# A change to a kernel

A Trainium2 kernel in raw Bass. Each change is traced through the code before it is run; then its result is given, and at the end why.

## The inputs

From the reference program:

~~~python
kernel_name = 'mk_recurrent_d1_jaxref_r4_1ce301'
~~~

The reference program's inputs, by name, type and shape:

~~~text
L0_attn_x: float32 [2, 2048, 256]
L0_attn_W_qkv: float32 [768, 256]
L0_attn_W_proj: float32 [256, 256]
L0_attn_b_proj: float32 [256]
L0_attn_ln_gamma: float32 [256]
L0_attn_ln_beta: float32 [256]
L0_attn_spatial_centers: float32 [256, 2]
L0_ffn_wqkv: float32 [2, 256, 1536]
L0_ffn_q_scale: float32 [2, 64]
L0_ffn_k_scale: float32 [2, 64]
L0_ffn_wo: float32 [2, 512, 256]
L0_ffn_ln_g: float32 [2, 256]
L0_ffn_ln_b: float32 [2, 256]
L0_ffn_w1: float32 [2, 256, 1364]
L0_ffn_b1: float32 [2, 1364]
L0_ffn_w2: float32 [2, 682, 256]
L0_ffn_b2: float32 [2, 256]
~~~

## The kernel

This version passes the check below. Parts that the changes do not touch are left out, as marked.

~~~python
from contextlib import ExitStack
import numpy as np
import concourse.bass as bass
from concourse import mybir
P = 128
F32 = mybir.dt.float32
BF16 = mybir.dt.bfloat16
ALU = mybir.AluOpType
ACT = mybir.ActivationFunctionType
AX = mybir.AxisListType
RMAX = bass.bass_isa.ReduceOp.max
BANK = 512
B, N, D = 2, 2048, 256
T = B * N
HEADS, HD = 16, 16
# ... lines 16 to 18 left out
CHUNK = 512
NCHUNK = T // CHUNK
JT = CHUNK // P
NMB = 2 * D // P
QC = N // CHUNK
KB = N // P
STEPS = B * QC * KB
GROUPS = B * QC
# ... lines 27 to 31 left out
LEAD = KB + 5
MSTEP = 13
PRING = 16
SRING = 3
ST_USES = STEPS + GROUPS
PAIRS = STEPS // 2
PV_USES = KB // 4 * 2
PVH = GROUPS * PV_USES
VW = 32
LAYERS = 2
WINDOW = 128
NWIN = N // WINDOW
LH, LD = 8, 64
INNER = LH * LD
PAIR = P // LD
NPAIR = LH // PAIR
# ... lines 48 to 53 left out
ITEMS = LAYERS * B
# ... lines 55 to 58 left out
HALF = CHUNK // 2
SUMS_STEP = 6
FIRST_STEP = 9
def build(nc, x, wqkT, wvT, wpT, b_proj, gamma, beta, centers, centersT, wqkv, qk_gain, qk_gain_swapped, rotary,
          wo, ln_gain, ln_bias, w1, b1, w2, b2, out):
    xT_dram = nc.dram_tensor("xT_scratch", (2, P, T), F32, kind="Internal").ap()
    q_dram = nc.dram_tensor("q_parts", (HEADS, PARTS * HD, T), BF16, kind="Internal").ap()
    k_dram = nc.dram_tensor("k_parts", (HEADS, PARTS * HD, T), BF16, kind="Internal").ap()
    res_dram = nc.dram_tensor("res_scratch", (T, D), F32, kind="Internal").ap()
    acc_dram = nc.dram_tensor("acc_scratch", (B, HEADS, P, N), F32, kind="Internal").ap()
    with ExitStack() as top:
        def sem(name):
            return top.enter_context(nc.semaphore(name))
# ... lines 72 to 76 left out
        wqkv_sb = keep("wqkv_sb", [P, LAYERS, 2, 3 * INNER], F32)
        w1_sb = keep("w1_sb", [P, LAYERS, 2, 2 * HB * HP], F32)
        w2_sb = keep("w2_sb", [HP, LAYERS, HB, D], F32)
        wp_sb = keep("wp_sb", [P, 2, D], F32)
        b1_sb = keep("b1_sb", [HP, LAYERS, 2 * HB], F32)
        b2_sb = keep("b2_sb", [P, LAYERS, 2], F32)
        lng_sb = keep("lng_sb", [P, LAYERS, 2], F32)
        lnb_sb = keep("lnb_sb", [P, LAYERS, 2], F32)
        gains = keep("gains", [P, LAYERS, 4, LD], F32)
# ... lines 86 to 104 left out
        xnT = phase1.enter_context(nc.sbuf_tensor("xnT", [P, 2, 2, CHUNK], F32))
# ... lines 106 to 110 left out
        rest = phase1.enter_context(nc.sbuf_tensor("rest", [P, NMB, CHUNK], F32))
        parts = phase1.enter_context(nc.sbuf_tensor("parts", [P, NMB, PARTS, CHUNK], BF16))
        phase1.close()
        q_aug = sb("q_aug", [P, B, N], BF16)
        k_aug = sb("k_aug", [P, B, N], BF16)
        v_cur = sb("v_cur", [P, B, KB, VW], F32)
        probs = sb("probs", [P, PRING, CHUNK], F32)
        acc_sb = sb("acc_sb", [P, CHUNK], F32)
        pair_max = sb("pair_max", [P, QC, 2], F32)
        row_max = sb("row_max", [P, QC], F32)
        shift = sb("shift", [P, QC, SHIFT_ROWS], BF16)
# ... lines 122 to 125 left out
        tables = fb("tables", [P, 4, LD])
        tab = fb("tab", [P, LAYERS, 4, LD])
# ... lines 128 to 131 left out
        xT = fb("xT", [P, LAYERS, B, 2, 1 + WINDOW])
        x1T = fb("x1T", [P, LAYERS, B, 2, 1 + WINDOW])
        kT = fb("kT", [P, LAYERS, B, NPAIR, 2 * WINDOW])
        vw = fb("vw", [P, LAYERS, B, 2, INNER])
# ... lines 136 to 161 left out
        wo_sb = fb("wo_sb", [P, LAYERS, NPAIR, D])
# ... lines 163 to 193 left out
        aug_loaded = [sem(f"aug_loaded{b}") for b in range(B)]
        v_copied = sem("v_copied")
        st_ready = sem("st_ready")
        smax_ready = sem("smax_ready")
        smax_read = sem("smax_read")
        max_step = sem("max_step")
        shift_ready = sem("shift_ready")
        shift_saved = sem("shift_saved")
        prob_ready = sem("prob_ready")
        bias_done = sem("bias_done")
        pv_done = sem("pv_done")
        acc_saved = sem("acc_saved")
        acc_stored = sem("acc_stored")
        phase1_end = sem("phase1_end")
# ... lines 208 to 213 stand in the diff
        final_in = [sem(f"final_in{b}") for b in range(B)]
        qk_ready = sem("qk_ready")
        v_ready = sem("v_ready")
        squares_done = sem("squares_done")
        norm_sums = sem("norm_sums")
        inv_norms = sem("inv_norms")
        q_crossed = sem("q_crossed")
        k_crossed = sem("k_crossed")
        k_added = sem("k_added")
        q_turned = sem("q_turned")
        k_turned = sem("k_turned")
        qT_done = sem("qT_done")
# ... lines 226 to 276 left out
        def parts_of(k):
            return (k // B) % LAYERS, k % B
# ... lines 279 to 286 left out
            return range(first, first + LH // 2)
        def is_final(k):
            return k % ITEMS >= ITEMS - B
        def final_of(i, k):
            return i * B + k % B
        def items(engine):
            yield 0, 0, True
            with engine.Fori(0, NWIN - 1) as i:
                for k in range(1, ITEMS + 1):
                    yield i, k, True
            for k in range(1, ITEMS):
                yield NWIN - 1, k, k < ITEMS - 1
# ... lines 299 to 310 stand in the diff
            sp.dma_start(wv_sb[:], wvT.rearrange("(k p) e -> p k e", p=P)).then_inc(consts_in, 16)
            sp.dma_start(gamma_sb[:], gamma.partition_broadcast(P)).then_inc(consts_in, 16)
            sp.dma_start(beta_sb[:], beta.partition_broadcast(P)).then_inc(consts_in, 16)
            sp.dma_start(bproj_sb[:], b_proj.partition_broadcast(P)).then_inc(consts_in, 16)
            sp.dma_start(crow[:], centersT.partition_broadcast(P)).then_inc(dist_in, 16)
            sp.dma_start(ccol[1:P, 0, :], centers[0:P - 1, :]).then_inc(dist_in, 16)
            sp.dma_start(ccol[0:1, 0, :], centers[0:1, :]).then_inc(dist_in, 16)
            sp.dma_start(ccol[:, 1, :], centers[P - 1:2 * P - 1, :]).then_inc(dist_in, 16)
            sp.dma_start(ccol[:, 2, :], centers[PTS - 1, :].partition_broadcast(P)).then_inc(dist_in, 16)
            xv = x.rearrange("b (c j p) d -> (b c) p j d", p=P, j=JT)
            def load(c, half):
                sp.dma_start(x_in[:, half], xv[c]).then_inc(x_loaded[half], 16)
            load(0, 0)
            load(1, 1)
            for u in range(2):
                nc.sync.sem_inc(xT_stored[u], 16)
            for mb in range(NMB):
                nc.sync.sem_inc(parts_stored[mb], 16 * PARTS)
            nc.sync.sem_inc(res_stored, 16)
            with nc.sync.Fori(0, NCHUNK // 2) as it:
                for u in range(2):
                    c = it * 2 + u
                    after_next = nc.sync.snap((c + 2) % NCHUNK)
                    token = nc.sync.snap(c * CHUNK)
                    sp.wait_ge(xn_ready, c + 1)
                    sp.dma_start(x_in[:, u], xv[bass.ds(after_next, 1)][0]).then_inc(x_loaded[u], 16)
                    sp.wait_ge(part3, c * NMB + 1)
                    sp.wait_ge(xnT_ready, c + 2)
                    sp.dma_start(xT_dram[:, :, bass.ds(token, CHUNK)].rearrange("k p t -> p k t"),
                                 xnT[:, u]).then_inc(xT_stored[u], 16)
                    for mb in range(NMB):
# ... lines 342 to 344 left out
                        dst = (q_dram if mb < 2 else k_dram)[heads:heads + P // HD, :, bass.ds(token, CHUNK)]
# ... lines 346 to 349 left out
                    sp.dma_start(res_dram[bass.ds(token, CHUNK), :].rearrange("(j p) d -> p j d", p=P),
# ... lines 351 to 358 left out
            nc.sync.sem_inc(phase1_end, 1)
            sp.wait_ge(phase1_end, 5)
            def load_aug(h, b):
                for dram, aug, first, single in ((q_dram, q_aug, 0, 0), (k_dram, k_aug, 1, 2)):
                    src = dram[bass.ds(h, 1), :, b * N:(b + 1) * N][0]
                    for row, part, n in ((0, first, 2), (2, single, 1), (3, 0, 3)):
                        sp.dma_start(aug[row * HD:(row + n) * HD, b, :],
                                     src[part * HD:(part + n) * HD]).then_inc(aug_loaded[b], 16)
            load_aug(0, 0)
            sp.dma_start(wqkv_sb[:], wqkv.rearrange("l (k p) e -> p l k e", p=P)).then_inc(ff_weights, 16)
            sp.dma_start(w1_sb[:], w1.rearrange("l (k p) e -> p l k e", p=P)).then_inc(ff_weights, 16)
            sp.dma_start(w2_sb[:], w2.rearrange("l (j p) e -> p l j e", p=HP)).then_inc(ff_weights, 16)
            sp.dma_start(wp_sb[:], wpT.rearrange("(k p) e -> p k e", p=P)).then_inc(ff_weights, 16)
            sp.dma_start(b1_sb[:], b1).then_inc(ff_weights, 16)
            sp.dma_start(b2_sb[:], b2).then_inc(ff_weights, 16)
            sp.dma_start(lng_sb[:], ln_gain).then_inc(ff_weights, 16)
            sp.dma_start(lnb_sb[:], ln_bias).then_inc(ff_weights, 16)
            for k, src in ((0, qk_gain), (1, qk_gain_swapped)):
                for l in range(LAYERS):
                    sp.dma_start(gains[:, l, k::2, :], src[l].partition_broadcast(P)).then_inc(ff_weights, 16)
# ... lines 379 to 407 stand in the diff
                    src = src.rearrange("h (g s d) t -> h g s d t", g=4, s=2)
                    for s_ in range(2):
                        for g in range(4):
                            sp.dma_start(heads_win[:, b, s_, f, g, :], src[:, g, s_]).then_inc(heads_in[b], 16)
            def load_finals(i):
                for b in range(B):
                    sp.wait_ge(result_stored[b], i * 16 + 16)
                    sp.dma_start(x_win[:, b], x[b, bass.ds(i * WINDOW, WINDOW), :]).then_inc(final_in[b], 16)
                    sp.dma_start(res_win[:, b], res_dram[bass.ds(i * WINDOW + b * N, WINDOW), :]).then_inc(final_in[b], 16)
            def store(i, b):
# ... lines 418 to 426 stand in the diff
                after = nc.sync.snap(i + 1)
                later = nc.sync.snap((i + 2) % NWIN)
                load_finals(i)
                for b in range(B):
                    sp.wait_ge(x_carried, at(i, b) + ITEMS)
                    load_window(after, b)
                for b in range(B):
                    sp.wait_ge(heads_ready, i * B + (b + 1))
                    load_heads(after, b)
                    if b == B - 1:
                        sp.wait_ge(tab_ready, i * LAYERS + 2 * LAYERS)
                        sp.dma_start(tables[:], rotary[bass.ds(later, 1)][0]).then_inc(tables_in, 16)
# ... lines 439 to 442 left out
            for b in range(B):
                sp.wait_ge(result_stored[b], 16 * (NWIN + 1))
                sp.wait_ge(final_in[b], 32 * NWIN)
                sp.wait_ge(x_window[b], 16 * NWIN)
                sp.wait_ge(heads_in[b], 16 * 16 * NWIN)
            sp.wait_ge(tables_in, 16 * (NWIN + 1))
        @block.gpsimd
        def _(pool):
# ... lines 451 to 458 left out
            with nc.gpsimd.Fori(0, NCHUNK) as c:
# ... lines 460 to 465 left out
                nc.gpsimd.tensor_tensor(xn2[:], xn2[:], gamma_sb[:].unsqueeze(1).to_broadcast([P, JT, D]),
                                        ALU.mult).then_inc(res_step, 1)
# ... lines 468 to 470 left out
            nc.gpsimd.sem_inc(phase1_end, 1)
# ... lines 472 to 475 left out
            pool.wait_ge(v_copied, 2)
            pool.wait_ge(v_saved, NCHUNK + 1)
            pool.wait_ge(bias_ready, 1)
            with nc.gpsimd.Fori(0, HEADS) as h:
                pool.wait_ge(pv_done, h * PVH + 1)
                for b in range(B):
                    nc.gpsimd.tensor_copy(v_cur[:, b, :, 0:HD],
                                          v_all[:, b * KB:(b + 1) * KB, bass.ds(h * HD, HD)]).then_inc(v_copied, 1)
                    for kb in range(3):
                        step = b * QC * KB + kb
                        pool.wait_ge(prob_ready, h * STEPS + (step + 2))
                        rows = P if kb < 2 else 1
# ... lines 488 to 497 stand in the diff
            nc.gpsimd.memset(half_power[:], -0.5).then_inc(ff_const, 1)
            nc.gpsimd.memset(one[:], 1.0).then_inc(ff_const, 1)
# ... lines 500 to 523 stand in the diff
                pool.wait_ge(norm_sums, at(i, k, 4 - n, 4))
                nc.gpsimd.tensor_tensor(norm, norm, half_power[:], ALU.pow).then_inc(inv_norms, 1)
            def carry_keys(i, k):
                l, b = parts_of(k)
                pool.wait_ge(scores_done, at(i, k, 2, 2))
                move(kT[:, l, b, :, 0:WINDOW], kT[:, l, b, :, WINDOW:]).then_inc(k_carried, 1)
            def widen_sums(i, k):
                b = k % B
                pool.wait_ge(inv_rows, at(i, k))
                nc.gpsimd.tensor_tensor(oT[:, b].rearrange("p j (r d) -> p (j r) d", d=LD),
                                        row_sums[:, b].unsqueeze(2).to_broadcast([P, LH, LD]),
                                        one[:].unsqueeze(1).to_broadcast([P, LH, LD]), ALU.mult).then_inc(widened, 1)
            def invert_deviation(i, k):
# ... lines 537 to 540 left out
            def carry_inputs(i, k):
                l, b = parts_of(k)
                pool.wait_ge(x1_ready, at(i, k))
                move(xT[:, l, b, :, 0:1], xT[:, l, b, :, WINDOW:]).then_inc(x_carried, 1)
            def carry_values(i, k):
                l, b = parts_of(k)
                pool.wait_ge(o_done, at(i, k))
                move(vw[:, l, b, 0], vw[:, l, b, 1]).then_inc(v_carried, 1)
# ... lines 549 to 552 left out
            def next_table(i, k):
                pool.wait_ge(k_crossed, at(i, k + 1))
                pool.wait_ge(tables_in, i * 16 + (16 * (k // ITEMS) + 32))
                rotary_table(k // B % LAYERS)
# ... lines 557 to 563 left out
                pool.wait_ge(heads_step, f + 1)
                nc.gpsimd.tensor_tensor(parts4[:, :, 0], parts4[:, :, 0], parts4[:, :, 1], ALU.add
                                        ).then_inc(heads_added, 1)
            def gate_branch(i, k):
                b, f = k % B, final_of(i, k)
                pool.wait_ge(tanh_done, f + 1)
                nc.gpsimd.tensor_tensor(silu[:, b], silu[:, b], one[:].to_broadcast([P, D]), ALU.add
                                        ).then_inc(result_step, 1)
                pool.wait_ge(y_kept, f + (1 + B))
                pool.wait_ge(result_step, f * 3 + 1)
                nc.gpsimd.tensor_tensor(silu[:, b], silu[:, b], y_tok[:, b], ALU.mult).then_inc(result_step, 1)
                pool.wait_ge(sum_ready, f + (1 + B))
                pool.wait_ge(result_step, f * 3 + 2)
# ... lines 577 to 585 stand in the diff
            for i, k, more in items(nc.gpsimd):
                widen_sums(i, k)
                if more:
                    invert_norms(i, k + 1, 1)
                invert_deviation(i, k)
                carry_inputs(i, k)
                if more:
                    invert_norms(i, k + 1, 0)
                if not is_final(k):
                    add_heads(i, k)
                carry_hidden(i, k)
                carry_values(i, k)
                if k > 0 and is_final(k - 1):
# ... lines 599 to 608 left out
        def _(act):
            act.wait_ge(dist_step, 5)
            nc.scalar.activation(dist[:], dist[:], ACT.Sqrt).then_inc(dist_sqrt, 1)
            nc.scalar.sem_inc(xnT_ready, 1)
            nc.scalar.sem_inc(v_saved, 1)
# ... lines 614 to 621 left out
            with nc.scalar.Fori(0, NCHUNK // 2) as it:
                for u in range(2):
# ... lines 624 to 637 left out
                    nc.scalar.copy(v_all[:, bass.ds(it * (2 * JT) + u * JT, JT), :],
                                   banks[:, 6:8, :].rearrange("p a (j d) -> p (a j) d", d=D)).then_inc(v_saved, 1)
            act.wait_ge(v_saved, NCHUNK + 1)
            nc.scalar.sem_inc(phase1_end, 1)
            act.wait_ge(phase1_end, 5)
            act.wait_ge(dist_scale, 1)
            nc.scalar.activation(bias_exp[:], dist[:], ACT.Exp, scale=dmax[:, 4:5]).then_inc(dist_exp, 1)
            def save_shift(group, use):
                b, qc = (group // QC) % B, group % QC
                nc.scalar.copy(q_aug[TERM_ROWS:AUG, b, qc * CHUNK:(qc + 1) * CHUNK],
                               banks[TERM_ROWS:AUG, use % SRING, 0:CHUNK // 2].bitcast(BF16)).then_inc(shift_saved, 1)
            def save_sums(h, group):
                act.wait_ge(pv_done, h * PVH + ((group + 1) * PV_USES + 1))
                act.wait_ge(acc_stored, (h * GROUPS + group) * 16 + 16)
                nc.scalar.copy(acc_sb[:], banks[:, 3, :]).then_inc(acc_saved, 1)
            nc.scalar.sem_inc(prob_ready, 1)
# ... lines 654 to 678 stand in the diff
                b = k % B
                act.wait_ge(qk_ready, at(i, k, n + 1, 2))
                nc.scalar.activation(squares[:, b, n], banks[:, lanes(b) + n, :], ACT.Square).then_inc(squares_done, 1)
            def keep_v(i, k):
                l, b = parts_of(k)
                act.wait_ge(v_ready, at(i, k))
                act.wait_ge(v_carried, at(i, k))
                nc.scalar.copy(vw[:, l, b, 1], banks[:, lanes(b) + 2, :]).then_inc(v_kept, 1)
            def keep_q(i, k):
                b = k % B
                act.wait_ge(qT_done, at(i, k))
                nc.scalar.copy(qT[:, b], banks[:, lanes(b) + 3, :]).then_inc(qT_kept, 1)
            def keep_k(i, k):
# ... lines 692 to 694 left out
                nc.scalar.copy(kT[:, l, b, :, WINDOW:],
# ... lines 696 to 765 left out
        def _(dve):
            dve.wait_ge(dist_in, 16 * 5)
            for kb in range(3):
                nc.vector.tensor_scalar(dist[:, kb, :], crow[:, 0, :], ccol[:, kb, 0:1], None, ALU.subtract)
                last = nc.vector.tensor_scalar(dtmp[:, kb, :], crow[:, 1, :], ccol[:, kb, 1:2], None, ALU.subtract)
            last.then_inc(dist_step, 1)
            dve.wait_ge(dist_step, 1)
            nc.vector.tensor_tensor(dist[:], dist[:], dist[:], ALU.mult).then_inc(dist_step, 1)
            nc.vector.tensor_tensor(dtmp[:], dtmp[:], dtmp[:], ALU.mult).then_inc(dist_step, 1)
# ... lines 775 to 780 left out
            nc.vector.tensor_scalar(dmax[:, 3:4], dmax[:, 1:2], DIST_MIN, -BIAS_STRENGTH, ALU.is_gt,
                                    ALU.mult).then_inc(dist_step, 1)
# ... lines 783 to 785 left out
            nc.vector.tensor_tensor(dmax[:, 4:5], dmax[:, 5:6], dmax[:, 3:4], ALU.mult).then_inc(dist_scale, 1)
            def layer_norm(c, n, src, dst, done):
# ... lines 788 to 795 left out
                nc.vector.tensor_tensor(between[:], between[:], between[:], ALU.mult)
                nc.vector.tensor_scalar(mv[:, n, :, 0], total[:, :, 0], 0.5, None, ALU.mult).then_inc(ln_dve[n], 1)
                dve.wait_ge(ln_dve[n], c * 5 + (3))
                nc.vector.scalar_tensor_tensor(between[:], between[:], D / 4.0, total[:, :, 1], ALU.mult,
                                               ALU.add).then_inc(ln_dve[n], 1)
                dve.wait_ge(ln_dve[n], c * 5 + (4))
                nc.vector.tensor_scalar(mv[:, n, :, 1], between[:], 1.0 / D, LN_EPS, ALU.mult, ALU.add
# ... lines 803 to 806 left out
                for j in range(JT):
                    last = nc.vector.tensor_scalar(dst[:, j, :], src[:, j, :], mv[:, n, j, 0:1], rstd[:, n, j:j + 1],
                                                   ALU.subtract, ALU.mult)
                last.then_inc(done, 1)
            nc.vector.sem_inc(rest_ready, NMB)
# ... lines 812 to 815 left out
            with nc.vector.Fori(0, NCHUNK // 2) as it:
# ... lines 817 to 830 left out
            nc.vector.sem_inc(phase1_end, 1)
# ... lines 832 to 837 left out
            def max_pair(before, t):
                q, half = (t // 2) % QC, t % 2
                dve.wait_ge(smax_ready, before + (t + 1))
                nc.vector.tensor_reduce(pair_max[:, q, half:half + 1], banks[:, 4 + 2 * (t % 2):6 + 2 * (t % 2), :],
                                        AX.XY, ALU.max).then_inc(smax_read, 1)
            def split_max(before, group):
                dve.wait_ge(smax_read, before * (PAIRS // GROUPS) + (group + 1) * (PAIRS // GROUPS) + 2)
                if group > 0:
                    dve.wait_ge(shift_saved, before + group)
                nc.vector.tensor_tensor(row_max[:], pair_max[:, :, 0], pair_max[:, :, 1], ALU.max).then_inc(max_step, 1)
                dve.wait_ge(max_step, before * 2 + (2 * group + 1))
                nc.vector.tensor_copy(shift[:, :, 0], row_max[:]).then_inc(max_step, 1)
                dve.wait_ge(max_step, before * 2 + (2 * group + 2))
                nc.vector.tensor_tensor(shift[:, :, 1], row_max[:], shift[:, :, 0], ALU.subtract).then_inc(shift_ready, 1)
            nc.vector.sem_inc(smax_read, 2)
            for t in range(PAIRS // GROUPS):
                max_pair(0, t)
# ... lines 855 to 872 stand in the diff
            H2 = LD // 2
            def cross(i, k, n, crossed_done):
                l, b = parts_of(k)
                if n == 0:
                    dve.wait_ge(tab_ready, i * LAYERS + (LAYERS * (k // ITEMS) + l + 1))
                dve.wait_ge(qk_ready, at(i, k, n + 1, 2))
                qk = banks[:, lanes(b) + n, :].rearrange("p (h d) -> p h d", d=LD)
                cos, sin = tab[:, l, 2 * n, :], tab[:, l, 2 * n + 1, :]
                cr = crossed[:, b, n].rearrange("p (h d) -> p h d", d=LD)
                nc.vector.tensor_tensor(turned[:, b, n].rearrange("p (h d) -> p h d", d=LD), qk,
                                        cos.unsqueeze(1).to_broadcast([P, LH, LD]), ALU.mult)
                for half in range(2):
                    o = slice(half * H2, (half + 1) * H2)
                    s_ = slice((1 - half) * H2, (2 - half) * H2)
                    last = nc.vector.tensor_tensor(cr[:, :, o], qk[:, :, s_],
                                                   sin[:, o].unsqueeze(1).to_broadcast([P, LH, H2]), ALU.mult)
# ... lines 889 to 893 left out
            def turn_k(i, k):
# ... lines 895 to 900 left out
                nc.vector.tensor_tensor(t8, t8, norms[:, b, LH:].unsqueeze(2).to_broadcast([P, LH, LD]),
                                        ALU.mult).then_inc(k_turned, 1)
# ... lines 903 to 908 left out
            def bound_norms(i, k, n):
# ... lines 910 to 912 left out
                nc.vector.tensor_scalar(norm, norm, NORM_MIN * NORM_MIN, 1.0 if n else QK_SCALE ** -2, ALU.max,
                                        ALU.mult).then_inc(norm_sums, 1)
            def largest(i, k, n):
# ... lines 916 to 920 left out
                nc.vector.sem_inc(scores_seen, 1)
# ... lines 922 to 931 left out
            def scale_o(i, k):
# ... lines 933 to 935 left out
                nc.vector.tensor_tensor(oT[:, b], banks[:, lanes(b), :].rearrange("p (j t) -> p j t", t=WINDOW),
                                        oT[:, b], ALU.mult).then_inc(o_kept, 1)
            def add_attention(i, k):
# ... lines 939 to 941 left out
                nc.vector.tensor_tensor(x1T[:, l, b, :, 1:], banks[:, lanes(b) + 1, 0:D]
                                        .rearrange("p (f t) -> p f t", t=WINDOW), xT[:, l, b, :, 1:],
                                        ALU.add).then_inc(x1_ready, 1)
            def normalise(i, k):
# ... lines 946 to 950 left out
                nc.vector.sem_inc(stats_seen, 1)
# ... lines 952 to 955 left out
                nc.vector.tensor_scalar(hn[:, b], h_tok, fmv[:, b, 0:1], fmv[:, b, 1:2],
                                        ALU.subtract, ALU.mult).then_inc(hn_ready, 1)
            def gate(i, k, part):
# ... lines 959 to 961 left out
                for j in range(4 * part, min(4 * part + 4, HB)):
                    last = nc.vector.scalar_tensor_tensor(
                        uT[:, b, j], banks[0:HP, lanes(b) + 2 + j // 4, (j % 4) * P:(j % 4 + 1) * P],
                        b1_sb[:, l, j:j + 1], gated[:, b, j], ALU.add, ALU.mult)
                last.then_inc(u_ready, 1)
            def add_hidden(i, k):
                l, b = parts_of(k)
                dve.wait_ge(w2_done, at(i, k))
                if l < LAYERS - 1:
                    dve.wait_ge(x_carried, at(i, k + B))
                    dst = xT[:, l + 1, b, :, 1:]
# ... lines 973 to 984 left out
            def scale_heads(i, k):
# ... lines 986 to 988 left out
                nc.vector.tensor_tensor(heads_T[:, b], heads_win[:, b, 0, :, 0, :], heads_win[:, b, 1, :, 0, :],
                                        ALU.mult).then_inc(heads_ready, 1)
# ... lines 991 to 1035 left out
        def _(pe):
            pe.wait_ge(pool_const, 2)
            pe.wait_ge(consts_in, 16 * NCONST)
            nc.tensor.sem_inc(xT_done, 1)
            nc.tensor.sem_inc(v_done, 1)
# ... lines 1041 to 1048 left out
            with nc.tensor.Fori(0, NCHUNK // 2) as it:
# ... lines 1050 to 1068 left out
            nc.tensor.sem_inc(phase1_end, 1)
            pe.wait_ge(phase1_end, 5)
            pe.wait_ge(dve_const, 1)
            def max_tile(before, t):
                pair, b, q, kq = t // 2, (t // (QC * KB)) % B, (t // (N // BANK)) % KB, t % (N // BANK)
                if t % 2 == 0:
                    pe.wait_ge(smax_read, before + (pair + 1))
                for m in range(0, P, CT):
                    last = nc.tensor.matmul(banks[m:m + CT, 4 + t % 4, :],
                                            q_aug[0:TERM_ROWS, b, q * P + m:q * P + m + CT],
                                            k_aug[0:TERM_ROWS, b, kq * BANK:(kq + 1) * BANK], start=True, stop=True)
                if t % 2 == 1:
                    last.then_inc(smax_ready, 1)
            def bank_free(h, first_step, use):
                first_use = use_of(first_step)
                if use < first_use + SRING:
                    pe.wait_ge(prob_ready, h * STEPS + (first_step + 1))
                    return
                group, kb = divmod(use - SRING, KB + 1)
                if kb == MSTEP + 1:
                    pe.wait_ge(shift_saved, h * GROUPS + (group + 2))
                else:
                    pe.wait_ge(prob_ready, h * STEPS + (group * KB + kb - (kb > MSTEP) + 2))
            def shift_rows(h, first_step, group, use):
                pe.wait_ge(shift_ready, h * GROUPS + (group + 1))
                bank_free(h, first_step, use)
                for j in range(JT):
                    last = nc.tensor.transpose(
                        banks[TERM_ROWS:AUG, (use - use_of(first_step)) % SRING, j * P // 2:(j + 1) * P // 2].bitcast(BF16),
                        shift[:, j, :], identb[:])
                last.then_inc(st_ready, 1)
            def scores_to_exp(h, first_step, step):
                group, kb, use = step // KB, step % KB, use_of(step)
                b, qc = (group // QC) % B, group % QC
                if kb == 0:
                    pe.wait_ge(shift_saved, h * GROUPS + (group + 1))
                    if group == QC:
                        pe.wait_ge(dve_const, 2)
                bank_free(h, first_step, use)
                for m in range(0, P, CT):
                    last = nc.tensor.matmul(banks[m:m + CT, (use - use_of(first_step)) % SRING, :],
                                            k_aug[0:AUG, b, kb * P + m:kb * P + m + CT],
                                            q_aug[0:AUG, b, qc * CHUNK:(qc + 1) * CHUNK], start=True, stop=True)
                last.then_inc(st_ready, 1)
            def weighted(h, group, first, half):
                b = group // QC
                if first == 0 and half == 0:
                    pe.wait_ge(acc_saved, h * GROUPS + (group + 1))
                    pe.wait_ge(v_copied, h * 2 + (3 + b))
                if half == 0:
                    if group % QC == 0 and first == 0:
                        pe.wait_ge(bias_done, h * 6 + (b * 3 + 3))
                    pe.wait_ge(prob_ready, h * STEPS + (group * KB + first + 5))
                cols = slice(half * HALF, (half + 1) * HALF)
                for g in range(4):
                    last = nc.tensor.matmul(banks[CT * g:CT * g + VW, 3, cols], v_cur[:, b, first + g, :],
                                            probs[:, (group * KB + first + g) % PRING, cols],
                                            start=(first == 0 and half == 0), stop=(first == KB - 4),
                                            skip_group_check=True)
                last.then_inc(pv_done, 1)
            nc.tensor.sem_inc(pv_done, 1)
            pe.wait_ge(aug_loaded[0], 16 * 6)
            for t in range(KB):
                max_tile(0, t)
# ... lines 1133 to 1162 stand in the diff
                if n == 0:
                    if l == 0:
                        pe.wait_ge(x_window[b], i * 16 + (16 * (k // ITEMS) + 16))
                    pe.wait_ge(x2_ready, at(i, k))
                for f in range(2):
                    last = nc.tensor.matmul(banks[:, lanes(b) + n, :], xT[:, l, b, f, 1 - f:1 - f + WINDOW],
                                            wqkv_sb[:, l, f, n * INNER:(n + 1) * INNER],
                                            start=(f == 0), stop=(f == 1))
                last.then_inc(qk_ready, 1)
            def project_v(i, k):
                l, b = parts_of(k)
                if l == 0:
                    pe.wait_ge(y_kept, final_of(i, k) + (B * (k // ITEMS) + 1))
                for f in range(2):
                    last = nc.tensor.matmul(banks[:, lanes(b) + 2, :], xT[:, l, b, f, 1 - f:1 - f + WINDOW],
# ... lines 1178 to 1181 left out
                pe.wait_ge(q_turned, at(i, k))
                if l == 0:
                    pe.wait_ge(sum_ready, final_of(i, k) + (B * (k // ITEMS) + 1))
                for j in range(NPAIR):
                    last = nc.tensor.transpose(banks[:, lanes(b) + 3, j * P:(j + 1) * P],
                                               turned[:, b, 0, j * P:(j + 1) * P], ident[:])
                last.then_inc(qT_done, 1)
            def transpose_k(i, k):
                b = k % B
                pe.wait_ge(k_turned, at(i, k))
                for j in range(NPAIR):
                    last = nc.tensor.transpose(banks[:, lanes(b), j * P:(j + 1) * P],
                                               turned[:, b, 1, j * P:(j + 1) * P], ident[:])
# ... lines 1195 to 1200 stand in the diff
                    pe.wait_ge(qT_kept, at(i, k))
                for j in range(NPAIR // 2):
                    for r in range(PAIR):
                        p = places(n)[j + r * (NPAIR // 2)]
                        rows = slice(r * LD, (r + 1) * LD)
                        col = (p % 2) * 2 * WINDOW
                        last = nc.tensor.matmul(banks[:, lanes(b) + p // 2, col:col + 2 * WINDOW],
                                                qT[rows, b, head_at(p) // 2, :], kT[rows, l, b, head_at(p) // 2, :],
                                                start=True, stop=True)
                last.then_inc(scores_done, 1)
            def transpose_probs(i, k, n):
                b = k % B
                pe.wait_ge(exp_done, at(i, k, n + 1, 2))
                for p in places(n):
                    for c in range(2):
                        col = ((p % 2) * 2 + c) * P
                        last = nc.tensor.transpose(banks[:, lanes(b) + p // 2, col:col + P],
                                                   masked[:, b, p, c * P:(c + 1) * P], ident[:])
                last.then_inc(pT_done, 1)
            def spread_sums(i, k):
                b = k % B
                pe.wait_ge(widened, at(i, k))
                pe.wait_ge(pT_kept, at(i, k, 2, 2))
                for j in range(NPAIR):
                    last = nc.tensor.transpose(banks[:, lanes(b) + 2, j * P:(j + 1) * P],
                                               oT[:, b, j, :], ident[:])
# ... lines 1227 to 1232 stand in the diff
                            hh = j * PAIR + r
                            last = nc.tensor.matmul(banks[r * LD:(r + 1) * LD, lanes(b), j * P:(j + 1) * P],
                                                    vw[:, l, b, c, hh * LD:(hh + 1) * LD], pT[:, b, place(hh), c, :],
                                                    start=(c == 0), stop=(c == 1))
# ... lines 1237 to 1242 stand in the diff
                        last = nc.tensor.matmul(banks[:, lanes(b) + 1, f * P:(f + 1) * P],
                                                wo_sb[:, l, j, f * P:(f + 1) * P], oT[:, b, j, :],
                                                start=(j == 0), stop=(j == NPAIR - 1))
                last.then_inc(wo_done, 1)
            def transpose_h(i, k):
                l, b = parts_of(k)
                pe.wait_ge(x1_ready, at(i, k))
                for f in range(2):
                    last = nc.tensor.transpose(banks[:, lanes(b) + 3, f * P:(f + 1) * P],
                                               x1T[:, l, b, f, 1 - f:1 - f + WINDOW], ident[:])
                last.then_inc(h_done, 1)
            def transpose_normed(i, k):
# ... lines 1255 to 1295 left out
            nc.tensor.sem_inc(proj_done, B)
# ... lines 1297 to 1330 left out
_INS = {
# ... lines 1332 to 1343 left out
    "rotary": lambda i: rotary_tables(),
    "wo": lambda i: i["L0_ffn_wo"],
# ... lines 1346 to 1352 left out
def rotary_tables():
    half = np.arange(0, LD, 2, dtype=np.float32)
    inv_freq = (np.float32(1.0) / np.float32(10000.0) ** (half / np.float32(LD))).astype(np.float32)
    t = np.arange(N, dtype=np.float32)
    freqs = np.concatenate([t[:, None] * inv_freq] * 2, axis=-1)
    base = (half + np.float32(0.4 * LD)) / np.float32(1.4 * LD)
    power = (t - np.float32(N // 2)) / np.float32(WINDOW // 2)
# ... lines 1360 to 1364 left out
    return np.ascontiguousarray(tabs.reshape(NWIN, WINDOW, 4, LD), dtype=np.float32)
# ... lines 1366 to 1374 left out
def kernel(**inputs):
# ... lines 1376 to 1385 left out
    out = nc.dram_tensor("out_0", (B, N, D), F32, kind="ExternalOutput").ap()
# ... lines 1387 to 1389 left out
~~~

## The check

Each version is built for the chip and then run in the instruction-level simulator with its race detector on. The run must end, and the outputs must be finite and agree with the reference within bounds. A version can fail by a data race, a semaphore race, a deadlock, NaN or inf, wrong values, a read of memory that it has not written, or a refusal by the build. The simulator fills memory that was never written with NaN and refuses most reads of bytes that still belong to an earlier tile.

## Change 1, to the kernel above

~~~diff
--- before.py
+++ after.py
@@ -208,6 +208,9 @@
         phase2_end = sem("phase2_end")
         ff_weights = sem("ff_weights")
         ff_const = sem("ff_const")
+        k_zeroed = sem("k_zeroed")
+        v_zeroed = sem("v_zeroed")
+        wo_in = sem("wo_in")
         tab_ready = sem("tab_ready")
         tables_in = sem("tables_in")
         x_window = [sem(f"x_window{b}") for b in range(B)]
@@ -299,12 +302,13 @@
         def use_of(step):
             return step + (step + KB - MSTEP - 1) // KB
         def turns(engine):
-            yield 0, range(FIRST_STEP)
-            with engine.Fori(0, HEADS) as h:
-                yield h, range(FIRST_STEP, FIRST_STEP + STEPS)
+            yield 0, range(FIRST_STEP), False
+            with engine.Fori(0, HEADS - 1) as h:
+                yield h, range(FIRST_STEP, FIRST_STEP + STEPS), False
+            yield HEADS - 1, range(FIRST_STEP, STEPS + SUMS_STEP + 1), True
         block = top.enter_context(nc.Block())
         NCONST = 5
-        FF_WEIGHTS = 16 * 13
+        FF_WEIGHTS = 16 * 12
         @block.sync
         def _(sp):
             sp.dma_start(wqk_sb[:], wqkT.rearrange("(k p) e -> p k e", p=P)).then_inc(consts_in, 16)
@@ -379,29 +383,37 @@
             nc.sync.sem_inc(acc_stored, 16)
             sp.wait_ge(st_ready, 1)
             load_aug(0, 1)
-            with nc.sync.Fori(0, HEADS) as h:
-                next_head = nc.sync.snap((h + 1) % HEADS)
+            def store_sums(h, group):
+                b, qc = group // QC, group % QC
+                sp.wait_ge(acc_saved, h * GROUPS + (group + 2))
+                sp.dma_start(acc_dram[b, bass.ds(h, 1), :, qc * CHUNK:(qc + 1) * CHUNK][0], acc_sb[:]
+                             ).then_inc(acc_stored, 16)
+            def load_window(w, b):
+                sp.dma_start(xT[:, 0, b, :, 1:], xT_dram[:, :, bass.ds(w * WINDOW + b * N, WINDOW)]
+                             .rearrange("k p t -> p k t")).then_inc(x_window[b], 16)
+            with nc.sync.Fori(0, HEADS - 1) as h:
+                next_head = nc.sync.snap(h + 1)
                 for group in range(GROUPS):
-                    b, qc = group // QC, group % QC
                     if group == QC - 1:
                         sp.wait_ge(st_ready, h * ST_USES + (STEPS // 2 + GROUPS // 2 + 1))
                         load_aug(next_head, 0)
                     if group == GROUPS - 1:
                         sp.wait_ge(st_ready, h * ST_USES + (ST_USES + 1))
                         load_aug(next_head, 1)
-                    sp.wait_ge(acc_saved, h * GROUPS + (group + 2))
-                    sp.dma_start(acc_dram[b, bass.ds(h, 1), :, qc * CHUNK:(qc + 1) * CHUNK][0], acc_sb[:]
-                                 ).then_inc(acc_stored, 16)
+                    store_sums(h, group)
+            for group in range(GROUPS):
+                store_sums(HEADS - 1, group)
+                if group == QC - 1:
+                    for b in range(B):
+                        load_window(0, b)
+                    sp.dma_start(tables[:], rotary[0]).then_inc(tables_in, 16)
             for b in range(B):
-                sp.wait_ge(aug_loaded[b], 16 * 6 * (HEADS + 1))
+                sp.wait_ge(aug_loaded[b], 16 * 6 * HEADS)
             sp.wait_ge(acc_stored, 16 * HEADS * GROUPS + 16)
             sp.wait_ge(phase2_end, 4)
-            sp.dma_start(wo_sb[:], wo.rearrange("l (k p) e -> p l k e", p=P)).then_inc(ff_weights, 16)
+            sp.dma_start(wo_sb[:], wo.rearrange("l (k p) e -> p l k e", p=P)).then_inc(wo_in, 16)
             for b in range(B):
                 nc.sync.sem_inc(result_stored[b], 16)
-            def load_window(w, b):
-                sp.dma_start(xT[:, 0, b, :, 1:], xT_dram[:, :, bass.ds(w * WINDOW + b * N, WINDOW)]
-                             .rearrange("k p t -> p k t")).then_inc(x_window[b], 16)
             def load_heads(w, b):
                 for f in range(2):
                     src = acc_dram[b, f * 8:(f + 1) * 8, :, bass.ds(w * WINDOW, WINDOW)]
@@ -418,9 +430,7 @@
                 sp.wait_ge(result_ready, i * B + (b + 1))
                 sp.dma_start(out[b, bass.ds(i * WINDOW, WINDOW), :], s_win[:, b]).then_inc(result_stored[b], 16)
             for b in range(B):
-                load_window(0, b)
                 load_heads(0, b)
-            sp.dma_start(tables[:], rotary[0]).then_inc(tables_in, 16)
             sp.wait_ge(tab_ready, LAYERS)
             sp.dma_start(tables[:], rotary[1]).then_inc(tables_in, 16)
             with nc.sync.Fori(0, NWIN - 1) as i:
@@ -488,10 +498,6 @@
                         tile = probs[0:rows, step % PRING, 1:PTS + 1]
                         nc.gpsimd.tensor_tensor(tile, tile, bias_exp[0:rows, kb, :], ALU.mult).then_inc(bias_done, 1)
             pool.wait_ge(bias_done, HEADS * 6)
-            nc.gpsimd.sem_inc(phase2_end, 1)
-            pool.wait_ge(phase2_end, 4)
-            nc.gpsimd.memset(kT[:], 0.0).then_inc(ff_const, 1)
-            nc.gpsimd.memset(vw[:], 0.0).then_inc(ff_const, 1)
             nc.gpsimd.memset(xT[:, 1], 0.0).then_inc(ff_const, 1)
             nc.gpsimd.memset(xT[:, 0, :, :, 0:1], 0.0).then_inc(ff_const, 1)
             nc.gpsimd.memset(x1T[:], 0.0).then_inc(ff_const, 1)
@@ -500,24 +506,31 @@
             nc.gpsimd.memset(mask_prev[:], 0.0).then_inc(ff_const, 1)
             nc.gpsimd.memset(mask[:, 0:WINDOW], MASKED).then_inc(ff_const, 1)
             nc.gpsimd.memset(mask[:, WINDOW:], 0.0).then_inc(ff_const, 1)
-            pool.wait_ge(ff_const, 10)
+            pool.wait_ge(ff_const, 8)
             nc.gpsimd.affine_select(out=mask_prev[:], in_=mask_prev[:], compare_op=ALU.is_ge, fill=MASKED, base=0,
                                     pattern=[[1, WINDOW]], channel_multiplier=-1).then_inc(ff_const, 1)
             nc.gpsimd.affine_select(out=mask[:, WINDOW:], in_=mask[:, WINDOW:], compare_op=ALU.is_ge, fill=MASKED,
                                     base=0, pattern=[[-1, WINDOW]], channel_multiplier=1).then_inc(ff_const, 1)
-            pool.wait_ge(ff_const, 12)
+            pool.wait_ge(ff_const, 10)
+            def rotary_table(l):
+                nc.gpsimd.tensor_tensor(tab[:, l], tables[:], gains[:, l], ALU.mult).then_inc(tab_ready, 1)
+            pool.wait_ge(ff_weights, FF_WEIGHTS)
+            pool.wait_ge(tables_in, 16)
+            for l in range(LAYERS):
+                rotary_table(l)
             for carried in (k_carried, v_carried, x_carried, x1_carried):
                 nc.gpsimd.sem_inc(carried, ITEMS)
             nc.gpsimd.sem_inc(mask_set, 1)
-            pool.wait_ge(ff_weights, FF_WEIGHTS)
+            nc.gpsimd.sem_inc(phase2_end, 1)
+            pool.wait_ge(phase2_end, 4)
+            nc.gpsimd.memset(kT[:, :, :, :, 0:WINDOW], 0.0).then_inc(k_zeroed, 1)
+            nc.gpsimd.memset(vw[:, :, :, 0], 0.0).then_inc(v_zeroed, 1)
             def move(dst, src):
                 shape = src.shape
                 ones = one[:]
                 while len(ones.shape) < len(shape):
                     ones = ones.unsqueeze(1)
                 return nc.gpsimd.tensor_tensor(dst, src, ones.to_broadcast(shape), ALU.mult)
-            def rotary_table(l):
-                nc.gpsimd.tensor_tensor(tab[:, l], tables[:], gains[:, l], ALU.mult).then_inc(tab_ready, 1)
             def invert_norms(i, k, n):
                 b = k % B
                 norm = norms[:, b, n * LH:(n + 1) * LH]
@@ -577,9 +590,6 @@
                 nc.gpsimd.tensor_tensor(s_win[:, b], s_win[:, b], silu[:, b], ALU.mult).then_inc(result_step, 1)
                 pool.wait_ge(result_step, f * 3 + 3)
                 nc.gpsimd.tensor_tensor(s_win[:, b], s_win[:, b], x_win[:, b], ALU.add).then_inc(result_ready, 1)
-            pool.wait_ge(tables_in, 16)
-            for l in range(LAYERS):
-                rotary_table(l)
             invert_norms(0, 0, 1)
             invert_norms(0, 0, 0)
             carry_keys(0, 0)
@@ -654,25 +664,27 @@
             nc.scalar.sem_inc(acc_saved, 1)
             act.wait_ge(st_ready, 1)
             save_shift(0, 0)
-            for h, steps in turns(nc.scalar):
+            for h, steps, ends in turns(nc.scalar):
                 first_use = use_of(steps[0])
                 for step in steps:
                     group, kb, use = step // KB, step % KB, use_of(step)
+                    if kb == SUMS_STEP and group > 0:
+                        save_sums(h, group - 1)
+                    if ends and step >= STEPS:
+                        continue
                     act.wait_ge(st_ready, h * ST_USES + (use + 2))
                     act.wait_ge(pv_done, h * PVH + (1 if step < PRING else (step - PRING) // 4 * 2 + 3))
                     nc.scalar.activation(probs[:, step % PRING, :], banks[:, (use - first_use) % SRING, :], ACT.Exp,
                                          scale=SCALE).then_inc(prob_ready, 1)
-                    if kb == MSTEP:
+                    if kb == MSTEP and not (ends and group + 1 == GROUPS):
                         act.wait_ge(st_ready, h * ST_USES + (use + 3))
                         save_shift(group + 1, use + 1 - first_use)
-                    if kb == SUMS_STEP and group > 0:
-                        save_sums(h, group - 1)
             act.wait_ge(acc_saved, HEADS * GROUPS + 1)
-            act.wait_ge(prob_ready, HEADS * STEPS + (FIRST_STEP + 1))
-            act.wait_ge(shift_saved, HEADS * GROUPS + 1)
+            act.wait_ge(prob_ready, HEADS * STEPS + 1)
+            act.wait_ge(shift_saved, HEADS * GROUPS)
             nc.scalar.sem_inc(phase2_end, 1)
             act.wait_ge(phase2_end, 4)
-            act.wait_ge(ff_const, 12)
+            act.wait_ge(ff_const, 10)
             act.wait_ge(ff_weights, FF_WEIGHTS)
             nc.scalar.sem_inc(y_kept, B)
             def square(i, k, n):
@@ -855,18 +867,19 @@
             split_max(0, 0)
             for t in range(PAIRS // GROUPS, (LEAD + 1) // 2 - 1):
                 max_pair(0, t)
-            for h, steps in turns(nc.vector):
+            for h, steps, ends in turns(nc.vector):
                 for step in steps:
-                    group, kb = step // KB, step % KB
                     tile = step + LEAD
+                    if ends and tile >= STEPS:
+                        continue
                     if tile % 2 == 1:
                         max_pair(h * PAIRS, tile // 2)
                     if tile % KB == KB - 1:
                         split_max(h * GROUPS, tile // KB)
-            dve.wait_ge(smax_read, HEADS * PAIRS + ((FIRST_STEP + LEAD) // 2 + 2))
+            dve.wait_ge(smax_read, HEADS * PAIRS + 2)
             nc.vector.sem_inc(phase2_end, 1)
             dve.wait_ge(phase2_end, 4)
-            dve.wait_ge(ff_const, 12)
+            dve.wait_ge(ff_const, 10)
             dve.wait_ge(ff_weights, FF_WEIGHTS)
             nc.vector.sem_inc(sum_ready, B)
             nc.vector.sem_inc(x2_ready, B)
@@ -1133,30 +1146,34 @@
             shift_rows(0, 0, 0, 0)
             for t in range(KB, LEAD):
                 max_tile(0, t)
-            for h, steps in turns(nc.tensor):
+            for h, steps, ends in turns(nc.tensor):
                 first_step = steps[0]
                 for step in steps:
                     group, kb = step // KB, step % KB
-                    if step > first_step:
+                    if step > first_step and not (ends and step >= STEPS):
                         scores_to_exp(h, first_step, step)
                     tile = step + LEAD
                     if tile == STEPS // 2:
                         pe.wait_ge(aug_loaded[1], h * 96 + 96)
-                    if tile == STEPS:
+                    if tile == STEPS and not ends:
                         pe.wait_ge(aug_loaded[0], h * 96 + 192)
-                    max_tile(h * PAIRS, tile)
+                    if not (ends and tile >= STEPS):
+                        max_tile(h * PAIRS, tile)
                     ago, first, half = PV_PLAN.get(kb, (-2 * GROUPS, 0, 0))
-                    if group + ago >= 0:
+                    if group + ago >= 0 and not (ends and group + ago >= GROUPS):
                         weighted(h, group + ago, first, half)
                     if step == first_step:
                         scores_to_exp(h, first_step, step)
-                    if kb == MSTEP:
+                    if ends and step == STEPS - KB + MSTEP:
+                        nc.tensor.sem_inc(st_ready, 1)
+                    elif kb == MSTEP:
                         shift_rows(h, first_step, group + 1, use_of(step) + 1)
             pe.wait_ge(pv_done, HEADS * PVH + 1)
-            pe.wait_ge(prob_ready, HEADS * STEPS + (FIRST_STEP + 1))
             nc.tensor.sem_inc(phase2_end, 1)
-            pe.wait_ge(phase2_end, 4)
-            pe.wait_ge(ff_const, 12)
+            pe.wait_ge(prob_ready, HEADS * STEPS + 1)
+            pe.wait_ge(acc_saved, HEADS * GROUPS + 1)
+            pe.wait_ge(smax_read, HEADS * PAIRS + 2)
+            pe.wait_ge(ff_const, 10)
             pe.wait_ge(ff_weights, FF_WEIGHTS)
             def project(i, k, n):
                 l, b = parts_of(k)
@@ -1195,6 +1212,8 @@
                 last.then_inc(kT_done, 1)
             def scores(i, k, n):
                 l, b = parts_of(k)
+                if k == 0 and n == 0:
+                    pe.wait_ge(k_zeroed, 1)
                 if n == 0:
                     pe.wait_ge(v_kept, at(i, k))
                     pe.wait_ge(kT_kept, at(i, k))
@@ -1227,6 +1246,8 @@
                 last.then_inc(spread_done, 1)
             def weighted_values(i, k):
                 l, b = parts_of(k)
+                if k == 0:
+                    pe.wait_ge(v_zeroed, 1)
                 for j in range(NPAIR):
                     for c in range(2):
                         for r in range(PAIR):
@@ -1237,6 +1258,8 @@
                 last.then_inc(o_done, 1)
             def project_o(i, k):
                 l, b = parts_of(k)
+                if k == 0:
+                    pe.wait_ge(wo_in, 16)
                 pe.wait_ge(o_kept, at(i, k))
                 for f in range(2):
                     for j in range(NPAIR):
~~~

### Trace

1. The diff, hunk by hunk.
   - New semaphores `k_zeroed`, `v_zeroed`, `wo_in`.
   - `turns` peels head 15 (steps 9..134, `ends` True); `FF_WEIGHTS` becomes 16·12.
   - SP: 15 looped heads, then a tail with `store_sums`, early `load_window(0, b)` and `tables`; the `wo` load counts on `wo_in`.
   - Pool: memsets and `rotary_table` move before `phase2_end`; kT and vw are zeroed only in the carried halves; ff_const targets drop by 2.
   - ACT: `save_sums` moves ahead of the exp; tail guards; new totals.
   - DVE: tail guards; new smax_read total.
   - PE: tail guards; a `sem_inc(st_ready, 1)` at step 125 in place of the last `shift_rows`; the `phase2_end` wait becomes waits on prob_ready, acc_saved and smax_read; new waits on `k_zeroed`, `v_zeroed`, `wo_in`.

2. Constants: STEPS = 2·4·16 = 128, GROUPS = 8, KB = 16, LEAD = 21, ST_USES = 136, PAIRS = 64, PVH = 64. Prologue steps are 0..8. Each looped head runs 9..136, which is 128 steps.

3. Do the ACT totals close? prob_ready gets 1 at the start, 9 in the prologue, 15·128 = 1920 in the loop and 119 in the tail (9..127): 2049 = HEADS·STEPS + 1. shift_saved gets 1 + 15·8 + 7 = 128 = HEADS·GROUPS. acc_saved gets 1 + 128, the last from `save_sums(15, 7)` at step 134, where kb = 6. All three match the new waits.

4. DVE: pairs 0..9 run before `turns`; step 0 has tile 21, pair 10. The tail stops at tile 127, pair 63, so smax_read = 2 + 16·64 = 1026, as awaited. The last `split_max(120, 7)` supplies shift_ready 128, which `shift_rows(15, 9, 7, ...)` needs. These counts agree.

5. SP: `load_aug` runs once initially and 15 times per b, so 16·6·16, as the tail waits. PE at h = 15 waits `aug_loaded[1]` for 15·96 + 96 = 1536, which is reached; the `aug_loaded[0]` wait for a next head is skipped by `not ends`. Weight loads: wqkv, w1, w2, wp, b1, b2, lng, lnb and four gains make 12. No hang arises here.

6. Can ACT's earlier `save_sums` deadlock? At kb = 6 it waits for all 8 pv_done of the previous group. PE can issue scores through kb = 8 while ACT has finished kb = 5, since `SRING` is 3. The tail ends at kb = 6. `PV_PLAN` is left out, so the exact last kb is not printed; nothing printed shows a product later than kb 6.

7. Pool's early writes: kT and vw stay behind `phase2_end`, and their other halves are written by `keep_k` and `keep_v` before `scores`, which waits v_kept and kT_kept. At k = 0 PE waits `k_zeroed` and `v_zeroed`; later items follow in PE order. `xT[..., 0:1]` is memset while SP loads columns 1:, which are disjoint. `tab` is made after ff_weights and tables_in and read after tab_ready. The addresses given by `fb` are left out, so aliasing with phase 2 buffers cannot be read off.

8. PE's dropped `phase2_end` wait: the projections overwrite banks read by exp, by save_sums and by the max reductions. prob_ready 2049, acc_saved 129 and smax_read 1026 each cover the last such read. The last save_shift was already awaited at kb = 0 of group 7. `wo_sb` has `wo_in`. That replacement holds.

9. The tail's st_ready. Expected value per use is h·136 + use + 2. Step 124: use = 124 + 126//16 = 131, wait base + 133. Step 125: use = 125 + 127//16 = 132, wait base + 134. Use 133 was the shift. Step 126: use 134, wait base + 136. Step 127: use 135, wait base + 137. So one increment must stand for use 133, and `nc.tensor.sem_inc(st_ready, 1)` supplies it. The final count is right.

10. Is that increment ordered after the matmuls of step 125? `scores_to_exp(15, 9, 125)` issues its column-tile matmuls, the last with `.then_inc(st_ready, 1)`. Tile 146 is beyond STEPS, so no `max_tile` follows. `weighted` may follow if `PV_PLAN` has kb 13, but its printed waits concern acc_saved, v_copied, bias_done and earlier prob_ready values, none of which depends on st_ready reaching base + 134. Then comes the bare `sem_inc`. The Trainium skill's PSUM page separates engine instructions from sequencer-only ones such as semaphore operations: the sequencer waits only for earlier instructions to be dispatched, so such an increment can fire while a matmul is in flight, and a completion signal belongs on the matmul.

11. Effect: before step 125's matmuls end, st_ready stands at base + 133 from step 124. If the bare increment lands now, it is base + 134 and ACT's `act.wait_ge(st_ready, h * ST_USES + (use + 2))` for step 125 passes. The exp would then read `banks[:, (132 - 9) % 3]` = bank 0 while PE still writes it. If step 124's own increment is also outstanding, its wait for base + 133 can be met the same way. In the old code use 133's increment was on a transpose, whose completion follows the matmuls.

12. Is there another closing wait? The other printed `sem_inc` calls prime a semaphore before its first engine increment, or, like PE's on phase2_end after `pe.wait_ge(pv_done, ...)`, follow a wait on completed work. No wait on st_ready or on step 125's prob_ready stands between the matmul and line `nc.tensor.sem_inc(st_ready, 1)`. Two different increments can satisfy one wait, and the printed lines leave that open.

13. Weighing: counts, aliasing guards and bank handover close where printed. What remains is st_ready at step 125 of head 15, met by either the matmul's increment or the sequencer's. The forecast is a semaphore race there, with the early read of bank 0 as its consequence; it depends on the simulator treating a bare increment as unordered with matmul completion.

Verdict before the run: it fails with a semaphore race (chance of passing: 37 in 100).

### Result

The version failed with a semaphore race.

~~~text
SemaphoreRace: PE (I-8078) increments semaphore 141:st_ready from 2174 to 2175 and is not ordered after Activation (I-2490)'s wait for it >= 2172, which can be met by PE (I-8058) (incremented it to 2172) and also by this update: on hardware the wait may pass after either.
~~~

## Trying a fix

Steps 10 to 12 found it. I-8078, from 2174 to 2175, is the bare `sem_inc`; 2172 is step 123's wait, use 130, and I-8058 its matmul. Use 133 no longer exists, so dropping its count beats stalling PE until the exps catch up.

~~~diff
--- before.py
+++ after.py
@@ -673,5 +673,5 @@
                     if ends and step >= STEPS:
                         continue
-                    act.wait_ge(st_ready, h * ST_USES + (use + 2))
+                    act.wait_ge(st_ready, h * ST_USES + (use + 2 - (ends and step > STEPS - KB + MSTEP)))
                     act.wait_ge(pv_done, h * PVH + (1 if step < PRING else (step - PRING) // 4 * 2 + 3))
                     nc.scalar.activation(probs[:, step % PRING, :], banks[:, (use - first_use) % SRING, :], ACT.Exp,
@@ -1165,7 +1165,5 @@
                     if step == first_step:
                         scores_to_exp(h, first_step, step)
-                    if ends and step == STEPS - KB + MSTEP:
-                        nc.tensor.sem_inc(st_ready, 1)
-                    elif kb == MSTEP:
+                    if kb == MSTEP and not (ends and group + 1 == GROUPS):
                         shift_rows(h, first_step, group + 1, use_of(step) + 1)
             pe.wait_ge(pv_done, HEADS * PVH + 1)
~~~

Every `st_ready` increment in the tail now belongs to a matmul or transpose. Step 125 brings 2174, steps 126 and 127 bring 2175 and 2176, and ACT waits for exactly those. SP's last wait, 2041, is unaffected, and bank numbers still follow `use_of`. No later printed wait needs the removed count. The remaining risk is a second fault behind this one: the early writes through `fb` buffers whose addresses are left out, or a bank handover in the tail. Chance of passing: 80 in 100.

The patched version passed the check.

The run confirms that waits of 2175 and 2176 fit the increments that are left and that no other fault shows in the simulator; the patched version was not run on a chip. The patch cures the fault by taking out the uncovered increment. It adds no wait and gives up no part of the change. The two hunks were tested together only.

## Why change 1 failed

The deciding rule is in the Trainium skill's page on PSUM: a sequencer increment waits only for earlier instructions to be dispatched. In front of step 125, `bank_free` awaits prob_ready 1920 + 124 = 2044, which orders only the exp of step 122, so the counts of steps 123 to 125 can all be outstanding. Before the change the increment sat on the last transpose of `shift_rows`, which completes after those matmuls. On a chip the exp of step 123 could read bank 1 during its write, a collision (not run).

The trace in hindsight. Steps 9 and 10 decided it: the count of the values, and the increment that does not wait for matmul completion. Step 11 is false in "st_ready stands at base + 133 from step 124": the exp of step 122 guarantees only base + 131. Step 12's "The other printed `sem_inc` calls prime a semaphore", or follow a wait, is unsupported for `scores_seen`, `stats_seen` and the `phase1_end` increments of SP, Pool, DVE and PE, since the lines before them are left out. Step 13 is too narrow in placing the race "at step 125 of head 15": the wait that the message names is that of step 123. Step 6 rests on the left-out `PV_PLAN` and step 7 on the left-out `fb`. The result settles step 13's doubt about how the simulator treats a bare increment, and the patched version's pass clears the totals and the bank handover in simulation.

To carry over. When a removed engine instruction carried a semaphore increment, do not take a bare `sem_inc` as its equal: check every earlier wait on that semaphore whose counted instructions may still be in flight, going back as far as the last ordered reader. The bare increment is safe for a wait when it is ordered after that wait or after the increments that the wait counts.
